# A change to a kernel

A Trainium2 kernel in raw Bass. Each change is traced through the code before it is run; then its result is given, and at the end why.

## The inputs

From the reference program:

~~~python
kernel_name = 'mk_flamingo_gated_d4_seqx_r4_61c94e'
~~~

The reference program's inputs, by name, type and shape:

~~~text
x: float32 [2, 1024, 256]
ctx_1024: float32 [2, 154, 256]
mask_BxS2_bk0: bool [2, 154]
g_xattn: float32 [4]
g_ffn: float32 [4]
L0_xattn_w_q: float32 [256, 256]
L0_xattn_w_k: float32 [256, 256]
L0_xattn_w_v: float32 [256, 256]
L0_ffn_Wr: float32 [256, 8]
L0_ffn_W1: float32 [8, 256, 1024]
L0_ffn_b1: float32 [8, 1024]
L0_ffn_W2: float32 [8, 1024, 256]
L0_ffn_b2: float32 [8, 256]
L1_xattn_ln_x_g: float32 [256]
L1_xattn_ln_x_b: float32 [256]
L1_xattn_ln_l_g: float32 [256]
L1_xattn_ln_l_b: float32 [256]
L1_xattn_q_gamma: float32 [64]
L1_xattn_k_gamma: float32 [64]
L1_xattn_W_q: float32 [256, 256]
L1_xattn_W_kv: float32 [256, 512]
L1_xattn_W_out: float32 [256, 256]
L1_xattn_b_out: float32 [256]
L1_ffn_W1: float32 [8, 256, 512]
L1_ffn_b1: float32 [8, 512]
L1_ffn_W3: float32 [8, 256, 512]
L1_ffn_b3: float32 [8, 512]
L1_ffn_W2: float32 [8, 512, 256]
L1_ffn_b2: float32 [8, 256]
L1_ffn_Wg: float32 [256, 8]
L1_ffn_bg: float32 [8]
L1_ffn_Wf: float32 [256, 256]
L1_ffn_bf: float32 [256]
L2_xattn_w_sim: float32 [768]
L2_xattn_b_sim: float32 [1]
L2_xattn_W_qv: float32 [1024, 256]
L2_xattn_b_qv: float32 [256]
L2_ffn_gate_w: float32 [8, 256]
L2_ffn_gate_b: float32 [8]
L2_ffn_rms_w: float32 [8]
L2_ffn_w1: float32 [8, 256, 512]
L2_ffn_b1: float32 [8, 512]
L2_ffn_w2: float32 [8, 512, 256]
L2_ffn_b2: float32 [8, 256]
L3_xattn_ln_g: float32 [256]
L3_xattn_ln_b: float32 [256]
L3_xattn_Wq: float32 [256, 1024]
L3_xattn_Wkv: float32 [256, 2048]
L3_xattn_Wm: float32 [256, 1024]
L3_xattn_Wo: float32 [1024, 256]
L3_xattn_bo: float32 [256]
L3_ffn_wg: float32 [32, 256]
L3_ffn_w1: float32 [32, 256, 256]
L3_ffn_w2: float32 [32, 256, 256]
L3_ffn_w3: float32 [32, 256, 256]
L3_ffn_sw1: float32 [256, 256]
L3_ffn_sw2: float32 [256, 256]
L3_ffn_sw3: float32 [256, 256]
~~~

## The kernel

This version passes the check below. Parts that the changes do not touch are left out, as marked.

~~~python
from contextlib import ExitStack, contextmanager
import concourse.bass as bass
from concourse import mybir
F32 = mybir.dt.float32
F32R = mybir.dt.float32r
I32 = mybir.dt.int32
U32 = mybir.dt.uint32
ALU = mybir.AluOpType
ACT = mybir.ActivationFunctionType
AX = mybir.AxisListType
P = 128
BATCH, SEQ, D = 2, 1024, 256
# ... lines 13 to 16 left out
CTX = 154
CTX_REST = CTX - P
CHUNKS = ((0, P), (P, CTX_REST))
EPS = 1e-5
TURN_BANKS = 4
class Steps:
    def __init__(self, engine, sem, first=0):
        self.engine, self.sem, self.first, self.n = engine, sem, first, 0
# ... lines 25 to 27 left out
    def wait(self):
        self.n += 1
        self.engine.wait_ge(self.sem, self.first + self.n)
# ... lines 31 to 43 left out
    for _ in range(3):
# ... lines 45 to 47 left out
def row_statistics(dve, chip, sem, first, source):
    with dve.Fori(0, TILES // 4) as i:
        for u in range(4):
            dve.bn_stats(tile_of(chip.stats, i * 4 + u), tile_of(source, i * 4 + u)).then_inc(sem, 1)
# ... lines 52 to 79 left out
def turn_act(act, chip, s, psum, scale=None, bias=None):
# ... lines 81 to 91 left out
class TurnSemaphores:
    def __init__(self, sem, stage):
        self.staged, self.turned, self.turned_read = sem(f"{stage}_staged"), sem(f"{stage}_turned"), sem(f"{stage}_turned_read")
def scope(nc, stack, stage, clear=True):
    def sb(name, shape, dtype=F32):
        return stack.enter_context(nc.sbuf_tensor(f"{stage}_{name}", shape, dtype))
    def psum(name, shape, dtype=F32):
        return stack.enter_context(nc.psum_tensor(f"{stage}_{name}", shape, dtype))
    semaphores = []
    def sem(name):
        semaphores.append(nc.alloc_semaphore(name=f"{stage}_{name}"))
        return semaphores[-1]
# ... lines 104 to 110 left out
class Chip:
    def __init__(self, nc, stack):
        sb, _, _ = scope(nc, stack, "chip", clear=False)
        self.x = sb("x", [P, TILES, D])
        self.xt = sb("xt", [P, DC, TOKENS])
        self.stage = sb("stage", [P, 2, D])
        self.stats = sb("stats", [P, TILES, 6])
        self.mean = sb("mean", [P, TILES])
        self.inv_std = sb("inv_std", [P, TILES])
        self.small_a = sb("small_a", [P, TILES])
        self.small_b = sb("small_b", [P, TILES])
        self.small_c = sb("small_c", [P, TILES])
        self.shift = sb("shift", [P, TILES])
        self.xn = sb("xn", [P, TILES, D])
        self.before = sb("before", [P, P])
        self.ident = sb("ident", [P, P])
        self.ones = sb("ones", [P, P])
        self.gates = sb("gates", [P, 8])
        self.ctx = sb("ctx", [P, BATCH, 2, D])
        self.ctxt = sb("ctxt", [P, DC, BATCH * CTX])
def setup(nc, chip, I):
    with ExitStack() as stack:
        sb, psum, sem = scope(nc, stack, "setup")
# ... lines 134 to 178 left out
        sb, psum, sem = scope(nc, stack, "l0a")
# ... lines 180 to 361 left out
        yield engine.snap(g, min_val=1, max_val=max_tiles)
# ... lines 363 to 367 left out
def l0_ffn(nc, chip, I):
    E, F = 8, 1024
# ... lines 370 to 372 left out
    MAX_TILES = TILES + E - 1
# ... lines 374 to 376 left out
    with ExitStack() as stack:
        sb, psum, sem = scope(nc, stack, "l0f")
# ... lines 379 to 397 left out
        (loaded, b_loaded, b2_loaded, zeroed, cleared, constants, norm_steps, b1_turned, b1_kept, routed, exped, chose, ranked, route_steps,
         placed, scattered, x_loaded, x_turned, x_kept, h_done, h_kept, y_done, y_kept, y_stored, added, y_free, passed) = (sem(n) for n in (
# ... lines 400 to 406 left out
        def load_expert(engine, e, u):
            engine.dma_start(w1[:, u, :, :], expert(I["L0_ffn_W1"], e).rearrange("(c p) f -> p c f", p=P)).then_inc(w_loaded[u], 16)
            engine.dma_start(w2[:, u, :, :], expert(I["L0_ffn_W2"], e).rearrange("(c p) d -> p c d", p=P)).then_inc(w_loaded[u], 16)
# ... lines 410 to 451 left out
        def _(pe):
# ... lines 453 to 475 left out
            with pe.Fori(0, E // 2) as i:
                for u in range(2):
                    pe.wait_ge(w_loaded[u], i * 32 + 32)
                    pe.sem_inc(passed, 1)
# ... lines 480 to 493 left out
        def _(act):
# ... lines 495 to 501 left out
            def run_expert(e, u, reload):
# ... lines 503 to 508 left out
                if reload:
                    done = act.snap(g, min_val=1, max_val=MAX_TILES + 1)
                    act.wait_ge(y_done, done)
# ... lines 512 to 560 left out
def l1_ffn(nc, chip, I):
    E, F, K = 8, 512, 2
    FC = F // P
    MAX_TILES = K * TILES + E - 1
# ... lines 565 to 567 left out
    with ExitStack() as stack:
        sb, psum, sem = scope(nc, stack, "l1f")
# ... lines 570 to 592 left out
        (loaded, b_loaded, b2_loaded, zeroed, cleared, constants, norm_steps, b_turned, b_kept, routed, exped, chose, ranked,
         route_steps, placed, scattered, x_loaded, x_turned, x_kept, h_done, h3_kept, h13_kept, h_kept, y_done, y_kept,
         y_stored, y_free, passed, mix_steps, mixed_turned, mixed_kept, out_done, added) = (sem(n) for n in (
# ... lines 596 to 603 left out
        def add_output(dve, t):
            dve.wait_ge(out_done, t + 1)
            dve.scalar_tensor_tensor(chip.x[:, t, :], p_h[:, 2 + t % 2, 0:D], chip.gates[:, 5:6], chip.x[:, t, :],
                                     ALU.mult, ALU.add).then_inc(added, 1)
        def load_expert(engine, e, u):
            engine.dma_start(w1[:, u, :, :], expert(I["L1_ffn_W1"], e).rearrange("(c p) f -> p c f", p=P)).then_inc(w_loaded[u], 16)
            engine.dma_start(w3[:, u, :, :], expert(I["L1_ffn_W3"], e).rearrange("(c p) f -> p c f", p=P)).then_inc(w_loaded[u], 16)
            engine.dma_start(w2[:, u, :, :], expert(I["L1_ffn_W2"], e).rearrange("(c p) d -> p c d", p=P)).then_inc(w_loaded[u], 16)
# ... lines 612 to 659 left out
        def _(pe):
# ... lines 661 to 683 left out
            with pe.Fori(0, E // 2) as i:
                for u in range(2):
                    pe.wait_ge(w_loaded[u], i * 48 + 48)
                    pe.sem_inc(passed, 1)
# ... lines 688 to 720 left out
        def _(act):
# ... lines 722 to 728 left out
            def run_expert(e, u, reload):
                with tiles_of_expert(act, tile_counts, e, g, MAX_TILES) as at:
                    act.wait_ge(y_done, at)
                    for first, end in ((0, 2), (2, 3), (3, 4)):
                        act.wait_ge(h13_kept, at * 4 + end)
                        act.activation(hidden[:, first:end, :], h13[:, first:end, :], ACT.Silu).then_inc(h_kept, 1)
                if reload:
                    done = act.snap(g, min_val=1, max_val=MAX_TILES + 1)
                    act.wait_ge(y_done, done)
# ... lines 738 to 816 left out
def l2_attention(nc, chip, I):
    with ExitStack() as stack:
        sb, psum, sem = scope(nc, stack, "l2a")
# ... lines 820 to 851 left out
        def _(pe):
# ... lines 853 to 896 left out
            pe.wait_ge(kept, 2 + TILES)
# ... lines 898 to 942 left out
        def _(pool):
            pool.sem_inc(kept, 2)
            pool.sem_inc(xhq_kept, 1)
            with pool.Fori(0, BATCH_TILES) as i:
                for u in range(BATCH):
                    pool.wait_ge(staged, i * 2 + (u + 1))
                    pool.tensor_copy(tile_of(chip.xn, i + u * BATCH_TILES), chip.stage[:, u, :]).then_inc(kept, 1)
# ... lines 950 to 962 left out
        def _(dve):
# ... lines 964 to 972 left out
            def normalize(i):
                for u in range(BATCH):
                    t = i + u * BATCH_TILES
                    dve.wait_ge(kept, i * 2 + (u + 1))
# ... lines 977 to 1016 left out
def l2_ffn(nc, chip, I):
    E, F = 8, 512
    FC = F // P
    BLOCK = 512
    BLOCKS = TOKENS // BLOCK
    with ExitStack() as stack:
        sb, psum, sem = scope(nc, stack, "l2f")
# ... lines 1024 to 1030 left out
        best, root, weight, other = (sb(n, [P, TILES]) for n in ("best", "root", "weight", "other"))
# ... lines 1032 to 1039 left out
        w_hi_made, w_lo_made, x_hi_made, x_lo_made, lo_made, passed = (sem(n) for n in ("w_hi_made", "w_lo_made", "x_hi_made", "x_lo_made", "lo_made", "passed"))
# ... lines 1041 to 1047 left out
        def pairs(engine, run):
# ... lines 1049 to 1065 left out
        def _(pool):
            with pool.Fori(0, E // 2) as i:
                for u in range(2):
                    pool.wait_ge(w_loaded[u], i * 32 + 32)
                    pool.wait_ge(y_done, i * (4 * BLOCKS) + (2 * (u + 1) * BLOCKS + 1))
                    pool.sem_inc(passed, 1)
                    pool.tensor_copy(w_hi[:, u, :, :], w[:, u, :, :]).then_inc(w_hi_made, 1)
        @block.tensor
        def _(pe):
# ... lines 1075 to 1088 left out
            def run(i, more):
                first = more
                def make_hidden(n):
# ... lines 1092 to 1098 left out
                    for f in range(FC):
                        pe.wait_ge(h_kept, at * FC + (f + 1))
                        for c in range(DC):
                            columns = slice(c * F + f * P, c * F + (f + 1) * P)
# ... lines 1103 to 1127 left out
        def _(act):
# ... lines 1129 to 1135 left out
            with act.Fori(0, E // 2) as i:
# ... lines 1137 to 1151 left out
        def _(dve):
# ... lines 1153 to 1173 left out
            inverse_root(dve, step, root[:], best[:], 1.0 / E, 1.1920929e-07, (weight[:], other[:]))
# ... lines 1175 to 1203 left out
            pairs(dve, run)
# ... lines 1205 to 1208 left out
            step(dve.tensor_scalar(other[:], weight[:], 1e-6, None, ALU.add))
            step(dve.reciprocal(other[:], other[:]))
            step(dve.tensor_tensor(weight[:], weight[:], other[:], ALU.mult))
            step(dve.tensor_scalar(weight[:], weight[:], chip.gates[:, 6:7], None, ALU.mult))
            with dve.Fori(0, TILES // 4) as i:
# ... lines 1214 to 1219 left out
KEY_CHUNKS = 10
BLOCK = 512
BLOCKS_PER_BATCH = SEQ // BLOCK
SLOTS_OF_UNIT = 2 * BLOCKS_PER_BATCH * KEY_CHUNKS
GROUPS = 4
# ... lines 1225 to 1230 stand in the diff
    if part == "kc":
        return slice(SEQ, KEYS)
    return slice(int(part[1]) * BLOCK, (int(part[1]) + 1) * BLOCK)
def head_rows(h):
    return (slice(0, HEAD), slice(HEAD, P)) if h == 0 else (slice(HEAD, P), slice(0, HEAD))
# ... lines 1236 to 1239 left out
class Uses:
    def __init__(self, names, done, read, maxima):
        self.names, self.done, self.read, self.maxima = names, done, read, maxima
    def bank(self, name):
        return self.names.index(name) % 2
    def done_with(self, name):
        return self.done + (self.names.index(name) + 1)
    def read_before(self, name):
        return self.read + self.names.index(name) // 2
    def read_with(self, name):
        return self.read + (self.names.index(name) // 2 + 1)
class Attention:
# ... lines 1252 to 1258 stand in the diff
        self.q2 = sb("q2", [P, 2, 2, SEQ], F32R)
        self.k1 = sb("k1", [P, 2, 2, KEYS], F32R)
        self.k2 = sb("k2", [P, 2, 2, KEYS], F32R)
        self.v = sb("v", [P, 2, KEY_CHUNKS, 2, HEAD + 1], F32R if split else F32)
        self.pt = sb("pt", [P, 4, BLOCK])
        if split:
            self.v_lo = sb("v_lo", [P, 2, KEY_CHUNKS, 2, HEAD + 1], F32R)
            self.pt_hi, self.pt_lo = sb("pt_hi", [P, self.pt_slots, BLOCK], F32R), sb("pt_lo", [P, self.pt_slots, BLOCK], F32R)
            self.v_kept, self.lo_made = sem("v_kept"), sem("lo_made")
        self.maxima = sb("maxima", [P, 16])
        self.minus = sb("minus", [8, 8])
        self.out = sb("out", [P, 2, BLOCK])
        self.totals = sb("totals", [P, BLOCK // P])
        self.inverse = sb("inverse", [1, BLOCK])
        self.shared = sb("shared", [P, BLOCK])
        self.out_t = sb("out_t", [P, 2, SEQ]) if out_t is None else out_t
        self.banks = banks = psum("banks", [P, 6, 512])
        self.s_bank, self.st_bank, self.o_bank = banks[:, 0:3, :], banks[:, 3:5, :], banks[:, 5, :]
# ... lines 1277 to 1283 stand in the diff
        self.spread_done, self.ot_done, self.passed = sem("spread_done"), sem("ot_done"), sem("passed")
        self.parts = Q_PARTS + V_PARTS if projected else ()
        self.first_order = list(self.parts + ("nA", "nB"))
        if projected:
            self.order = list(Q_PARTS + V_PARTS + FIRST_OUT + ("nA",) + LAST_OUT + ("nB",))
        else:
            self.order = list(FIRST_OUT + ("nA",) + LAST_OUT + ("nB",))
        self.prologue = Uses(self.first_order, 0, 0, 0)
    def uses_before(self, unit):
        first, each = len(self.first_order), len(self.order)
        return unit * each + first, unit * (each // 2) + first // 2
    def cycle(self, unit):
        done, read = self.uses_before(unit)
# ... lines 1297 to 1309 stand in the diff
def attention_prepare(pool, chip, a):
    ones = lambda ap: pool.memset(ap.bitcast(F32), 1.0).then_inc(a.prepared, 1)
    zeros = lambda ap: pool.memset(ap.bitcast(F32), 0.0).then_inc(a.prepared, 1)
    ones(a.k2[HEAD:HEAD + 8, :, 0, :])
    zeros(a.k2[0:HEAD, :, 1, :])
    zeros(a.q2[0:HEAD, :, 1, :])
    pool.wait_ge(a.prepared, 2)
    ones(a.k2[0:8, :, 1, :])
    ones(a.v[:, :, :, :, HEAD:HEAD + 1])
    if a.split:
# ... lines 1320 to 1325 stand in the diff
    bank = a.side[:, uses.bank(name), :]
    if not (isinstance(unit, int) and uses is a.prologue and uses.read_before(name) == 0):
        pe.wait_ge(a.side_read[uses.bank(name)], uses.read_before(name))
    if name[0] == "n":
        h = "AB".index(name[1])
        pe.wait_ge(a.maxed, uses.maxima + 8 * (h + 1))
        ins = pe.transpose(bank[0:8, 0:P], a.maxima[:, h * 8:h * 8 + 8], chip.ident[:])
    elif name[0] == "o":
        t = int(name[1])
        if t == 0:
            pe.wait_ge(a.ot_done, number(unit, -3) + 3)
            project.w_out_ready(pe, unit, u)
# ... lines 1338 to 1361 stand in the diff
def score_slot(n):
    return 8 + 2 * n if n < 8 else 23 + (n - 8) * 13 // 7
def side_slots(projected):
    at = {}
    if projected:
        for j, name in enumerate(Q_PARTS + V_PARTS):
            at[name] = 2 + j
    for j, name in enumerate(FIRST_OUT):
        at[name] = 14 + 2 * j
# ... lines 1371 to 1386 stand in the diff
            pe.wait_ge(a.lo_made, unit * SLOTS_OF_UNIT + (n + 1 + a.exp_slots))
        else:
            pe.wait_ge(a.exped, unit * SLOTS_OF_UNIT + (n + 1 + 2))
        if c == 0:
            pe.wait_ge(a.o_kept, number(unit, n // 10))
        slot = n % a.pt_slots
        parts = ((a.v, a.pt_hi), (a.v_lo, a.pt_hi), (a.v, a.pt_lo)) if a.split else ((a.v, a.pt),)
        for k, (v, pt) in enumerate(parts):
            ins = pe.matmul(a.o_bank[0:HEAD + 1, :], v[0:rows, u, c, h, :], pt[0:rows, slot, :],
                            start=c == 0 and k == 0, stop=c == KEY_CHUNKS - 1 and k == len(parts) - 1)
        ins.then_inc(a.pv_done, 1)
    for n in range(SLOTS_OF_UNIT):
        b, h, c = n // 20, (n // 10) % 2, n % 10
        row, rows = key_chunk(c)
        pe.wait_ge(a.exped, unit * SLOTS_OF_UNIT + (n + 1))
        queries = slice(b * BLOCK, (b + 1) * BLOCK)
        second = second_rows(h)
        pe.matmul(a.st_bank[0:rows, n % 2, :], a.k1[:, u, h, row:row + rows], a.q1[:, u, h, queries], start=True, stop=False)
        pe.matmul(a.st_bank[0:rows, n % 2, :], a.k2[second, u, h, row:row + rows], a.q2[second, u, h, queries],
# ... lines 1406 to 1420 stand in the diff
        b, h, c = n // 20, (n // 10) % 2, n % 10
        row, rows = key_chunk(c)
        act.wait_ge(a.pv_done, unit * SLOTS_OF_UNIT + (n + 1))
# ... lines 1424 to 1429 stand in the diff
            act.activation(a.pt_hi[0:rows, n % a.pt_slots, :], a.st_bank[0:rows, n % 2, :], ACT.Exp, bias=bias, scale=scale)
        act.activation(a.pt[0:rows, n % 4, :], a.st_bank[0:rows, n % 2, :], ACT.Exp, bias=bias, scale=scale).then_inc(a.exped, 1)
        if following:
            for name, slot in slots.items():
                if slot == n and name in uses.names:
# ... lines 1435 to 1447 stand in the diff
    if name[0] == "v":
        j = int(name[1])
        for c in (2 * j, 2 * j + 1):
# ... lines 1451 to 1453 left out
        ins.then_inc(a.v_kept if a.split else a.side_read[uses.bank(name)], 1)
        return
    to, columns = (a.q1 if name[0] == "q" else a.k1), part_columns(name)
    for h in range(2):
        hi, _ = head_rows(h)
        act.copy(to[hi, u, h, columns], bank[hi, 0:columns.stop - columns.start]).then_inc(a.hi_kept, 1)
def keep_part_dve(dve, a, uses, name, unit, u):
    bank = a.side[:, uses.bank(name), :]
    if name[0] == "n":
        h = "AB".index(name[1])
        dve.wait_ge(a.side_done, uses.done_with(name))
        dve.tensor_tensor(a.q2[extra_rows(h), u, h, :].rearrange("p (t q) -> p t q", q=P),
                          bank[0:8, 0:P].unsqueeze(1).to_broadcast([8, 8, P]), spread(a.minus[:], P), ALU.mult
                          ).then_inc(a.side_read[uses.bank(name)], 1)
        return
    if name[0] == "v" and a.split:
# ... lines 1470 to 1476 left out
        ins.then_inc(a.side_read[uses.bank(name)], 1)
    if name not in Q_PARTS:
        return
    columns = part_columns(name)
    dve.wait_ge(a.hi_kept, unit * 10 + 2 * (Q_PARTS.index(name) + 1))
    for h in range(2):
        hi, other = head_rows(h)
        source = a.q1 if name[0] == "q" else a.k1
        out = a.q2[hi, u, h, columns] if name[0] == "q" else a.k1[other, u, h, columns]
        ins = dve.tensor_tensor(out, bank[hi, 0:columns.stop - columns.start], source[hi, u, h, columns].bitcast(F32), ALU.subtract)
    ins.then_inc(a.side_read[uses.bank(name)], 1)
def add_output(dve, chip, a, uses, name, u):
    t = int(name[1]) + u * BATCH_TILES
    dve.wait_ge(a.side_done, uses.done_with(name))
    dve.scalar_tensor_tensor(chip.x[:, t, :], a.side[:, uses.bank(name), 0:D], a.gate, chip.x[:, t, :],
                             ALU.mult, ALU.add).then_inc(a.side_read[uses.bank(name)], 1)
def largest(dve, a, unit, n):
    banks = a.s_bank if unit is not None else a.first_banks[n % 2]
    dve.wait_ge(a.scored, (n + 1) if unit is None else unit * 16 + (n + 1))
    dve.tensor_reduce(a.maxima[:, n:n + 1], banks.rearrange("p a b -> p (a b)")[:, 0:KEYS], AX.X, ALU.max).then_inc(a.maxed, 1)
# ... lines 1497 to 1509 stand in the diff
            if project.dve is not None:
                project.dve(dve, unit + 1, 1 - u, n)
# ... lines 1512 to 1514 left out
        if a.split:
            slot, rows = n % a.pt_slots, key_chunk(n % 10)[1]
            dve.wait_ge(a.exped, unit * SLOTS_OF_UNIT + (n + 1 + 2))
# ... lines 1518 to 1527 left out
def invert_group(dve, a, k, g):
    dve.wait_ge(a.moved, k * 16 + 16)
    dve.reciprocal(a.totals[:], a.totals[:]).then_inc(a.inverted, 1)
def scale_group(pool, a, k, g, parity):
    pool.wait_ge(a.ot_done, k + 2)
    pool.wait_ge(a.returned, k * 16 + 16)
    pool.sem_inc(a.passed, 1)
    pool.partition_broadcast(a.shared[0:HEAD, :], a.inverse[:], channels=HEAD).then_inc(a.spread_done, 1)
    pool.wait_ge(a.spread_done, k + 2)
    pool.sem_inc(a.passed, 1)
# ... lines 1538 to 1553 stand in the diff
        extra("v4")
    move_totals(sp, a, number(unit, 1), 1)
    if extra is not None:
        extra("o7")
    move_totals(sp, a, number(unit, 2), 2)
def attention_start_act(act, chip, a):
    act.wait_ge(a.prepared, a.prepares)
# ... lines 1561 to 1563 left out
        ins = act.copy(a.out[HEAD:HEAD + 1, 1, n * P:(n + 1) * P], chip.ones[HEAD:HEAD + 1, :])
    ins.then_inc(a.o_kept, 1)
def attention_end(sp, dve, pool, a, last):
    k = number(last, 3)
    if sp is not None:
        move_totals(sp, a, k, 3)
    if dve is not None:
# ... lines 1571 to 1595 stand in the diff
        for m in range(8):
# ... lines 1597 to 1611 stand in the diff
    pool.tensor_tensor(chip.x[:], chip.x[:], gb.unsqueeze(1).to_broadcast([P, TILES, D]), ALU.add).then_inc(gb_made, 1)
def normalize_first_act(act, chip, sem, xn_made):
    act.wait_ge(sem, NORM_STEPS + 1)
# ... lines 1615 to 1626 left out
def l1_attention(nc, chip, I):
    PAIRS = 2
    INNER = 2 * HEAD * PAIRS
    HEADS = 2 * PAIRS
# ... lines 1631 to 1633 left out
    with ExitStack() as kept_stack:
        sb, _, sem = scope(nc, kept_stack, "l1a")
        k_t = sb("k_t", [P, PAIRS, BATCH * KEYS])
        v_all = sb("v_all", [P, TILES + CT, INNER])
        wo = sb("wo", [P, PAIRS, D])
# ... lines 1639 to 1643 left out
        with ExitStack() as stack:
            sb, psum, sem = scope(nc, stack, "l1p")
            w = sb("w", [P, DC, 3 * INNER])
            rows_in, columns = sb("rows_in", [10, P]), sb("columns", [P, 10])
# ... lines 1648 to 1654 left out
            banks, pt, pc = psum("banks", [P, 4, 512]), psum("pt", [P, 2, 512]), psum("pc", [P, 2, 512])
            pq, pv = banks[:, 0:2, :], banks[:, 2:4, :]
# ... lines 1657 to 1667 left out
            def _(sp):
                for k, name in enumerate(("ln_x_g", "ln_x_b", "ln_l_g", "ln_l_b")):
                    sp.dma_start(rows_in[2 * k:2 * k + 2, :], I["L1_xattn_" + name].rearrange("(c p) -> c p", p=P)).then_inc(loaded, 16)
                for k, name in enumerate(("q_gamma", "k_gamma")):
# ... lines 1672 to 1687 left out
            def _(pe):
# ... lines 1689 to 1691 left out
                for b in range(BATCH):
                    for c, (row, rows) in enumerate(CHUNKS):
# ... lines 1694 to 1697 left out
                turn_pe(pe, chip, turn, banks)
# ... lines 1699 to 1711 left out
                for t in range(TILES + CT):
# ... lines 1713 to 1716 left out
                    if t < TILES:
                        source, at, first = chip.xt, t * P, 0
                    else:
                        source, at, first = ctxn_t, (t - TILES) // 2 * CTX + CHUNKS[t % 2][0], INNER
# ... lines 1721 to 1736 left out
            def _(act):
                act.wait_ge(rows_turned, 1)
                act.copy(columns[:], pt[:, 0, 0:10]).then_inc(rows_kept, 1)
# ... lines 1740 to 1746 left out
                for k in range(CT):
# ... lines 1748 to 1750 left out
                    for c in range(DC):
                        ins = act.activation(ctxn_t[:, c, at:at + rows], pt[:, k % 2, c * P:c * P + rows], ACT.Identity,
                                             bias=columns[:, 2 + c:3 + c], scale=columns[:, c:c + 1])
# ... lines 1754 to 1762 left out
                for t in range(TILES + CT):
                    rows, bank = tile_rows(t), t % 2
                    act.wait_ge(qk_turned, t + 1)
                    if t < TILES:
                        b, at = t // BATCH_TILES, t % BATCH_TILES * P
                        act.mul(q_t[:, :, t * P:(t + 1) * P], pt[:, bank, 0:INNER].rearrange("p (j q) -> p j q", j=PAIRS),
                                columns[:, 8:9]).then_inc(q_kept, 1)
                    else:
                        b, at = (t - TILES) // 2, SEQ + CHUNKS[t % 2][0]
                    act.mul(k_t[:, :, b * KEYS + at:b * KEYS + at + rows],
                            pt[:, bank, INNER:2 * INNER].rearrange("p (j q) -> p j q", j=PAIRS)[:, :, 0:rows], columns[:, 9:10]
# ... lines 1774 to 1810 left out
        with ExitStack() as stack:
            sb, psum, sem = scope(nc, stack, "l1a2")
            a = Attention(sb, psum, sem, projected=False, gate=chip.gates[:, 1:2],
                                  out_t=chip.xn[:, 0:8, :].rearrange("p (u t) d -> p u (t d)", u=2))
            lo_kept = sem("lo_kept")
            mask = Mask(row=mask_row, ones=mask_ones, columns=mask_columns)
            block = stack.enter_context(nc.Block())
            def source_of(name, pair, b):
                columns = part_columns(name)
                if name[0] == "q":
                    return q_t[:, pair, b * SEQ + columns.start:b * SEQ + columns.stop]
                return k_t[:, pair, b * KEYS + columns.start:b * KEYS + columns.stop]
            def keep_hi_act(act, unit, u, n):
                if 2 <= n < 7:
                    name = Q_PARTS[n - 2]
                    to = a.q1 if name[0] == "q" else a.k1
                    for h in range(2):
                        hi, _ = head_rows(h)
                        act.copy(to[hi, u, h, part_columns(name)], source_of(name, unit // 2, u)[hi]).then_inc(a.hi_kept, 1)
# ... lines 1830 to 1836 left out
            def keep_lo_dve(dve, unit, u, n):
# ... lines 1838 to 1840 left out
                dve.wait_ge(a.hi_kept, unit * 10 + 2 * (n - 1))
                for h in range(2):
                    hi, other = head_rows(h)
                    columns = part_columns(name)
                    hi_values = (a.q1 if name[0] == "q" else a.k1)[hi, u, h, columns].bitcast(F32)
                    out = a.q2[hi, u, h, columns] if name[0] == "q" else a.k1[other, u, h, columns]
# ... lines 1847 to 1853 stand in the diff
            @block.tensor
            def _(pe):
                pe.sem_inc(a.pv_done, a.pt_slots)
                pe.wait_ge(wo_loaded, 16)
                first_maxima_pe(pe, chip, a, project, mask)
# ... lines 1859 to 1866 stand in the diff
                for n in range(8):
                    keep_hi_act(act, 0, 0, n)
                attention_units(act, PAIRS, lambda unit, u, following: attention_act(
                    act, a, unit, u, uses_of(unit, following), SCALE, project, mask, following))
            @block.vector
            def _(dve):
                dve.wait_ge(a.prepared, a.prepares)
                for n in range(8):
                    keep_lo_dve(dve, 0, 0, n)
                first_maxima_dve(dve, a)
# ... lines 1877 to 1883 stand in the diff
                attention_prepare(pool, chip, a)
# ... lines 1885 to 1896 stand in the diff
    INNER = 2 * HEAD * PAIRS
    SCALE = HEAD ** -0.5
    with ExitStack() as stack:
        sb, psum, sem = scope(nc, stack, "l3a")
# ... lines 1901 to 1905 left out
        a = Attention(sb, psum, sem, projected=True, gate=chip.gates[:, 3:4], split=True)
# ... lines 1907 to 1910 left out
        def load_weights(sp, pair):
            for k, (name, at) in enumerate((("L3_xattn_Wq", 0), ("L3_xattn_Wkv", 0), ("L3_xattn_Wkv", INNER), ("L3_xattn_Wm", 0))):
                sp.dma_start(w[:, k, :, :], I[name].rearrange("(c p) n -> p c n", p=P)[:, :, bass.ds(pair * P + at, P)]).then_inc(w_loaded, 16)
        def load_w_out(sp, pair):
            sp.dma_start(wo[:], I["L3_xattn_Wo"][bass.ds(pair * P, P), :]).then_inc(wo_loaded, 16)
        def project_pe(pe, bank, name, unit, u):
            if name == "q0" and u == 0:
                first = isinstance(unit, int) and unit == 0
# ... lines 1919 to 1930 left out
            if name == "kc":
                out, source, at, k = bank[:, 0:CTX], chip.ctxt, u * CTX, 3
            else:
                out, source, at = bank[:, 0:BLOCK], chip.xt, base + int(name[1]) * BLOCK
            for c in range(DC):
                ins = pe.matmul(out, w[:, k, c, :], source[:, c, at:at + out.shape[1]], start=c == 0, stop=c == DC - 1)
# ... lines 1937 to 1943 stand in the diff
            sp.dma_start(ln_rows[0:DC, :], I["L3_xattn_ln_g"].rearrange("(c p) -> c p", p=P)).then_inc(loaded, 16)
            sp.dma_start(ln_rows[DC:2 * DC, :], I["L3_xattn_ln_b"].rearrange("(c p) -> c p", p=P)).then_inc(loaded, 16)
# ... lines 1946 to 1952 stand in the diff
                        return
# ... lines 1954 to 1968 stand in the diff
            pe.sem_inc(a.pv_done, a.pt_slots)
            pe.wait_ge(loaded, 48)
            pe.transpose(a.side[:, 0, 0:2 * DC], ln_rows[:], chip.ident[0:2 * DC, 0:2 * DC]).then_inc(ln_turned, 1)
            turn_pe(pe, chip, turn, a.banks)
            pe.wait_ge(turn.turned_read, TILES)
            pe.wait_ge(wo_loaded, 16)
            first_maxima_pe(pe, chip, a, project)
# ... lines 1976 to 1983 stand in the diff
            act.wait_ge(ln_turned, 1)
            act.copy(ln[:], a.side[:, 0, 0:2 * DC]).then_inc(ln_kept, 1)
            act.wait_ge(ln_kept, 1)
            normalize_first_act(act, chip, norm_steps, xn_made)
            turn_act(act, chip, turn, a.banks, scale=ln[:, 0:DC], bias=ln[:, DC:2 * DC])
            for name in a.parts:
                keep_part_act(act, a, a.prologue, name, 0, 0)
            attention_units(act, PAIRS, lambda unit, u, following: attention_act(
                act, a, unit, u, (a.cycle if following else a.last)(unit), SCALE, project, following=following))
        @block.vector
        def _(dve):
# ... lines 1995 to 1998 left out
            dve.wait_ge(a.prepared, a.prepares)
            dve.wait_ge(gb_made, 2)
            dve.sem_inc(a.lo_made, a.exp_slots)
            for name in a.parts:
                keep_part_dve(dve, a, a.prologue, name, 0, 0)
            first_maxima_dve(dve, a)
# ... lines 2005 to 2011 stand in the diff
            attention_prepare(pool, chip, a)
            add_bias_pool(pool, chip, xn_made, gb_made, gb[:])
            pool.wait_ge(gb_made, 2)
# ... lines 2015 to 2022 stand in the diff
    G, KEPT_GROUPS = 8, 4
    FC = F // P
    CAP = TOKENS * K * 5 // (E * 4)
    SLOTS_USED = E * CAP
    PIECES = ((0, P), (P, P), (2 * P, CAP - 2 * P))
# ... lines 2028 to 2032 left out
    with ExitStack() as stack:
        sb, psum, sem = scope(nc, stack, "l3f")
# ... lines 2035 to 2066 left out
        def slot_rows(slots, rows, e, u):
            last, n = PIECES[2]
            return ((slots[bass.ds(e * CAP, 2 * P), :].rearrange("(t p) d -> p t d", p=P), rows[:, u, 0:2, :]),
                    (slots[bass.ds(e * CAP + last, n), :], rows[0:n, u, 2, :]))
# ... lines 2071 to 2073 left out
        def experts(engine, run):
            with engine.Fori(0, E // 2 - 1) as i:
# ... lines 2076 to 2306 left out
        _, _, sem = scope(nc, stack, "store")
# ... lines 2308 to 2315 left out
        chip = Chip(nc, stack)
# ... lines 2317 to 2331 left out
    arrays, I = {}, {}
# ... lines 2333 to 2335 left out
        I[name] = nc.dram_tensor(f"in_{name}", a.shape, mybir.dt.from_np(a.dtype), kind="ExternalInput").ap()
# ... lines 2337 to 2340 left out
~~~

## The check

Each version is built for the chip and then run in the instruction-level simulator with its race detector on. The run must end, and the outputs must be finite and agree with the reference within bounds. A version can fail by a data race, a semaphore race, a deadlock, NaN or inf, wrong values, a read of memory that it has not written, or a refusal by the build. The simulator fills memory that was never written with NaN and refuses most reads of bytes that still belong to an earlier tile.

## Change 1, to the kernel above

~~~diff
--- before.py
+++ after.py
@@ -1225,6 +1225,7 @@
 Q_PARTS = ("q0", "q1", "k0", "k1", "kc")
 V_PARTS = ("v0", "v1", "v2", "v3", "v4")
 FIRST_OUT, LAST_OUT = ("o0", "o1", "o2", "o3"), ("o4", "o5", "o6", "o7")
+OWN_FIRST, OWN_LAST = ("e0", "e1", "e2", "e3"), ("e4", "e5", "e6", "e7")
 def key_chunk(c):
     return c * P, min(P, KEYS - c * P)
 def part_columns(part):
@@ -1252,7 +1253,7 @@
     def __init__(self, sb, psum, sem, projected, gate, split=False, out_t=None):
         self.gate, self.split = gate, split
         self.lag = 4 if split else 2
-        self.pt_slots = 6 if split else 4
+        self.pt_slots = 5 if split else 4
         self.exp_slots = 4
         self.prepares = 8 if split else 7
         self.q1 = sb("q1", [P, 2, 2, SEQ], F32R)
@@ -1277,7 +1278,8 @@
         self.first_banks = (banks[:, 0:3, :], banks[:, 3:6, :])
         self.side = psum("side", [P, 2, 512])
         self.side_read = [sem("side_read0"), sem("side_read1")]
-        self.prepared, self.side_done, self.hi_kept, self.dup_kept = sem("prepared"), sem("side_done"), sem("hi_kept"), sem("dup_kept")
+        self.prepared, self.side_done, self.hi_kept = sem("prepared"), sem("side_done"), sem("hi_kept")
+        self.q_doubled, self.k_doubled = sem("q_doubled"), sem("k_doubled")
         self.scored, self.maxed, self.st_done, self.exped = sem("scored"), sem("maxed"), sem("st_done"), sem("exped")
         self.pv_done, self.o_kept, self.moved = sem("pv_done"), sem("o_kept"), sem("moved")
         self.inverted, self.returned, self.row_returned = sem("inverted"), sem("returned"), sem("row_returned")
@@ -1297,13 +1299,14 @@
         return Uses(self.order, done, read, unit * 16 + 16)
     def last(self, unit):
         done, read = self.uses_before(unit)
-        return Uses(list(FIRST_OUT + LAST_OUT), done, read, 0)
+        return Uses(list(FIRST_OUT + LAST_OUT + OWN_FIRST), done, read, 0)
     def epilogue(self, unit):
         done, read = self.uses_before(unit)
-        return Uses(list(FIRST_OUT + LAST_OUT), done + 8, read + 4, 0)
+        return Uses(list(OWN_LAST), done + 12, read + 6, 0)
 class Projection:
-    def __init__(self, pe, act, dve, kept, w_out_ready, w_out):
-        self.pe, self.act, self.dve, self.kept, self.w_out_ready, self.w_out = pe, act, dve, kept, w_out_ready, w_out
+    def __init__(self, pe, act, dve, kept, keys_ready, w_out_ready, w_out):
+        self.pe, self.act, self.dve, self.kept, self.keys_ready = pe, act, dve, kept, keys_ready
+        self.w_out_ready, self.w_out = w_out_ready, w_out
 class Mask:
     def __init__(self, row, ones, columns):
         self.row, self.ones, self.columns = row, ones, columns
@@ -1320,6 +1323,8 @@
         zeros(a.v_lo[:, :, :, :, HEAD:HEAD + 1])
     zeros(a.out_t[:, 1, :])
     pool.tensor_scalar(a.minus[:], chip.ident[0:8, 0:8], -1.0, None, ALU.mult).then_inc(a.prepared, 1)
+def is_first(unit):
+    return isinstance(unit, int) and unit == 0
 def number(unit, g):
     return unit * GROUPS + (g + 1)
 def side_pe(pe, chip, a, uses, name, unit, u, project):
@@ -1338,24 +1343,30 @@
         if t == 4:
             pe.wait_ge(a.ot_done, number(unit, -1) + 3)
         ins = pe.matmul(bank[:, 0:D], a.out_t[:, 1 - u, t * P:(t + 1) * P], project.w_out(unit), start=True, stop=True)
+    elif name[0] == "e":
+        t = int(name[1])
+        if t % 4 == 0:
+            pe.wait_ge(a.ot_done, number(unit, 1 if t == 0 else 3) + 3)
+            project.w_out_ready(pe, unit + 1, 1 - u)
+        ins = pe.matmul(bank[:, 0:D], a.out_t[:, u, t * P:(t + 1) * P], project.w_out(unit + 1), start=True, stop=True)
     else:
         ins = project.pe(pe, bank, name, unit, u)
     ins.then_inc(a.side_done, 1)
-def scores_pe(pe, a, unit, u, n, mask):
+def scores_pe(pe, a, unit, u, n, mask, uses, project):
     h, t = n // 8, n % 8
-    hi, _ = head_rows(h)
     banks = a.s_bank if unit is not None else a.first_banks[n % 2]
     if n == 0:
-        pe.wait_ge(a.hi_kept, 10 if unit is None else unit * 10 + 10)
+        project.keys_ready(pe, 0 if unit is None else unit, uses)
+        pe.wait_ge(a.q_doubled, 64 if unit is None else unit * 64 + 64)
     if unit is not None:
         pe.wait_ge(a.maxed, unit * 16 + n)
     elif n >= 2:
         pe.wait_ge(a.maxed, n - 1)
-    lhs = a.q1[hi, u, h, t * P:(t + 1) * P]
+    lhs = a.q1[:, u, h, t * P:(t + 1) * P]
     for c in range(3):
         at, end = c * BLOCK, min((c + 1) * BLOCK, KEYS)
         masked = mask is not None and c == 2
-        ins = pe.matmul(banks[:, c, 0:end - at], lhs, a.k1[hi, u, h, at:end], start=True, stop=not masked)
+        ins = pe.matmul(banks[:, c, 0:end - at], lhs, a.k1[:, u, h, at:end], start=True, stop=not masked)
         if masked:
             ins = pe.matmul(banks[:, c, 0:end - at], mask.ones[0:1, :], mask.row[0:1, u * CTX:(u + 1) * CTX], start=False, stop=True)
     ins.then_inc(a.scored, 1)
@@ -1371,16 +1382,18 @@
     at["nA"], at["nB"] = 24, 38
     for j, name in enumerate(LAST_OUT):
         at[name] = 28 + 2 * j
+    for j, name in enumerate(OWN_FIRST):
+        at[name] = 36 + j
     return at
 def attention_pe(pe, chip, a, unit, u, uses, project, mask=None, following=True):
     slots = side_slots(bool(a.parts))
-    pe.wait_ge(a.dup_kept, unit * 10 + 10)
+    pe.wait_ge(a.k_doubled, unit * 96 + 96)
     before = uses.read
     for bank in range(2):
         pe.wait_ge(a.side_read[bank], before)
     if project.kept is not None:
         project.kept(pe, unit)
-    def multiply_values(n):
+    def multiply_values(unit, u, n):
         b, h, c = n // 20, (n // 10) % 2, n % 10
         row, rows = key_chunk(c)
         if a.split:
@@ -1406,15 +1419,18 @@
                   start=False, stop=True).then_inc(a.st_done, 1)
         for name, slot in slots.items():
             if slot == n and name in uses.names:
-                side_pe(pe, chip, a, uses, name, unit, u if name[0] == "o" else 1 - u, project)
+                side_pe(pe, chip, a, uses, name, unit, u if name[0] in "oe" else 1 - u, project)
         if following:
             for m in range(16):
                 if score_slot(m) == n:
-                    scores_pe(pe, a, unit + 1, 1 - u, m, mask)
+                    scores_pe(pe, a, unit + 1, 1 - u, m, mask, uses, project)
         if n >= a.lag:
-            multiply_values(n - a.lag)
-    for n in range(SLOTS_OF_UNIT - a.lag, SLOTS_OF_UNIT):
-        multiply_values(n)
+            multiply_values(unit, u, n - a.lag)
+        elif not is_first(unit):
+            multiply_values(unit - 1, 1 - u, SLOTS_OF_UNIT + n - a.lag)
+    if not following:
+        for n in range(SLOTS_OF_UNIT - a.lag, SLOTS_OF_UNIT):
+            multiply_values(unit, u, n)
 def attention_act(act, a, unit, u, uses, scale, project, mask=None, following=True):
     slots = side_slots(bool(a.parts))
     for n in range(SLOTS_OF_UNIT):
@@ -1424,6 +1440,8 @@
         act.wait_ge(a.st_done, unit * SLOTS_OF_UNIT + (n + 1))
         if n % 10 == a.lag and n > 10:
             keep_group(act, a, unit, n // 10 - 1)
+        if n == a.lag and not is_first(unit):
+            keep_group(act, a, unit - 1, GROUPS - 1)
         bias = mask.columns[0:rows, u * 2 + c - 8:u * 2 + c - 7] if mask is not None and c >= 8 else 0.0
         if a.split:
             act.wait_ge(a.lo_made, unit * SLOTS_OF_UNIT + (n + 1))
@@ -1435,13 +1453,14 @@
                     keep_part_act(act, a, uses, name, unit + 1, 1 - u)
             if project.act is not None:
                 project.act(act, unit + 1, 1 - u, n)
-    keep_group(act, a, unit, GROUPS - 1)
+    if not following:
+        keep_group(act, a, unit, GROUPS - 1)
 def keep_group(act, a, unit, g):
     act.wait_ge(a.pv_done, unit * SLOTS_OF_UNIT + (10 * (g + 1) + a.pt_slots))
     act.wait_ge(a.ot_done, number(unit, g) + 1)
     act.copy(a.out[0:HEAD + 1, g % 2, :], a.o_bank[0:HEAD + 1, :]).then_inc(a.o_kept, 1)
 def keep_part_act(act, a, uses, name, unit, u):
-    if name[0] in "no":
+    if name[0] in "noe":
         return
     bank = a.side[:, uses.bank(name), :]
     act.wait_ge(a.side_done, uses.done_with(name))
@@ -1497,13 +1516,14 @@
 def attention_dve(dve, chip, a, unit, u, uses, project, following=True):
     slots = side_slots(bool(a.parts))
     for n in range(SLOTS_OF_UNIT):
-        g, k = (3 if n < 10 else n // 10 - 1), number(unit, n // 10 - 1)
-        if n % 10 == (4 if n < 10 else 7 if a.split else 6):
-            invert_group(dve, a, k, g)
+        if n == 12:
+            invert_group(dve, a, number(unit, -1), 3)
+        if n > 10 and n % 10 == (7 if a.split else 6):
+            invert_group(dve, a, number(unit, n // 10 - 1), n // 10 - 1)
         for name, slot in slots.items():
             if slot == n and name in uses.names:
-                if name[0] == "o":
-                    add_output(dve, chip, a, uses, name, 1 - u)
+                if name[0] in "oe":
+                    add_output(dve, chip, a, uses, name, 1 - u if name[0] == "o" else u)
                 else:
                     keep_part_dve(dve, a, uses, name, unit + 1, 1 - u)
         if following:
@@ -1538,16 +1558,13 @@
     b, (hi, _) = g // 2, head_rows(g % 2)
     pool.tensor_tensor(a.out_t[hi, parity, b * BLOCK:(b + 1) * BLOCK], a.out[0:HEAD, g % 2, :], a.shared[0:HEAD, :],
                        ALU.mult).then_inc(a.ot_done, 1)
-def attention_pool(pool, a, unit, u, following=True):
+def attention_pool(pool, a, unit, u):
     scale_group(pool, a, number(unit, -1), 3, 1 - u)
-    if following:
-        pool.wait_ge(a.ot_done, number(unit, -1) + 3)
-        pool.sem_inc(a.passed, 1)
-        double_parts(pool, a, unit + 1, 1 - u)
-    pool.wait_ge(a.dup_kept, unit * 10 + (20 if following else 10))
     for g in range(GROUPS - 1):
         scale_group(pool, a, number(unit, g), g, u)
-def attention_sync(sp, a, unit, u, extra=None):
+def attention_sync(sp, a, unit, u, following=True, extra=None):
+    if following:
+        double_parts(sp, a, unit + 1, 1 - u)
     move_totals(sp, a, number(unit, -1), 3)
     move_totals(sp, a, number(unit, 0), 0)
     if extra is not None:
@@ -1571,25 +1588,23 @@
         invert_group(dve, a, k, 3)
     if pool is not None:
         scale_group(pool, a, k, 3, 1)
-def double_parts(pool, a, unit, u):
+def double_parts(sp, a, unit, u):
     for j, name in enumerate(Q_PARTS):
-        pool.wait_ge(a.hi_kept, unit * 10 + 2 * (j + 1))
-        pool.sem_inc(a.passed, 1)
+        sp.wait_ge(a.hi_kept, unit * 10 + 2 * (j + 1))
         columns = part_columns(name)
         for h in range(2):
             hi, other = head_rows(h)
             if name[0] == "q":
-                out, source = a.q1[other, u, h, columns], a.q1[hi, u, h, columns]
+                sp.dma_start(a.q1[other, u, h, columns].bitcast(F32), a.q1[hi, u, h, columns].bitcast(F32)).then_inc(a.q_doubled, 16)
             else:
-                out, source = a.k2[hi, u, h, columns], a.k1[hi, u, h, columns]
-            pool.tensor_copy(out, source.bitcast(F32)).then_inc(a.dup_kept, 1)
+                sp.dma_start(a.k2[hi, u, h, columns].bitcast(F32), a.k1[hi, u, h, columns].bitcast(F32)).then_inc(a.k_doubled, 16)
 def first_maxima_pe(pe, chip, a, project, mask=None):
     pe.wait_ge(a.prepared, a.prepares)
     for name in a.parts:
         side_pe(pe, chip, a, a.prologue, name, 0, 0, project)
     for h in range(2):
         for m in range(8):
-            scores_pe(pe, a, None, 0, 8 * h + m, mask)
+            scores_pe(pe, a, None, 0, 8 * h + m, mask, a.prologue, project)
         side_pe(pe, chip, a, a.prologue, "n" + "AB"[h], 0, 0, project)
 def first_maxima_dve(dve, a):
     for h in range(2):
@@ -1597,15 +1612,15 @@
             largest(dve, a, None, 8 * h + m)
         keep_part_dve(dve, a, a.prologue, "n" + "AB"[h], 0, 0)
 def attention_units(engine, pairs, cycle):
+    units = BATCH * pairs
+    cycle(0, 0, True)
     if pairs > 2:
-        with engine.Fori(0, pairs - 1) as i:
-            for u in range(BATCH):
-                cycle(i * BATCH + u, u, True)
-    else:
-        for u in range(BATCH):
-            cycle(u, u, True)
-    cycle(BATCH * (pairs - 1), 0, True)
-    cycle(BATCH * (pairs - 1) + 1, 1, False)
+        with engine.Fori(0, pairs - 2) as i:
+            cycle(i * BATCH + 1, 1, True)
+            cycle(i * BATCH + 2, 0, True)
+    cycle(units - 3, 1, True)
+    cycle(units - 2, 0, True)
+    cycle(units - 1, 1, False)
 def add_bias_pool(pool, chip, xn_made, gb_made, gb):
     pool.wait_ge(gb_made, 1)
     pool.wait_ge(xn_made, TILES)
@@ -1847,7 +1862,8 @@
                     ins = dve.tensor_tensor(out, source_of(name, unit // 2, u)[hi], hi_values, ALU.subtract)
                 ins.then_inc(lo_kept, 1)
             project = Projection(
-                pe=None, act=keep_hi_act, dve=keep_lo_dve, kept=lambda pe, unit: pe.wait_ge(lo_kept, unit * 5 + 5),
+                pe=None, act=keep_hi_act, dve=keep_lo_dve, kept=None,
+                keys_ready=lambda pe, unit, uses: pe.wait_ge(lo_kept, unit * 5 + 5),
                 w_out_ready=lambda pe, unit, u: None,
                 w_out=lambda unit: wo[:, max(unit - 1, 0) // 2, :])
             uses_of = lambda unit, following: (a.cycle if following else a.last)(unit)
@@ -1859,8 +1875,8 @@
                 attention_units(pe, PAIRS, lambda unit, u, following: attention_pe(
                     pe, chip, a, unit, u, uses_of(unit, following), project, mask, following))
                 last = BATCH * PAIRS - 1
-                for name in FIRST_OUT + LAST_OUT:
-                    side_pe(pe, chip, a, a.epilogue(last), name, last + 1, 0, project)
+                for name in OWN_LAST:
+                    side_pe(pe, chip, a, a.epilogue(last), name, last, 1, project)
             @block.scalar
             def _(act):
                 attention_start_act(act, chip, a)
@@ -1877,7 +1893,7 @@
                 attention_units(dve, PAIRS, lambda unit, u, following: attention_dve(
                     dve, chip, a, unit, u, uses_of(unit, following), project, following))
                 attention_end(None, dve, None, a, BATCH * PAIRS - 1)
-                for name in FIRST_OUT + LAST_OUT:
+                for name in OWN_LAST:
                     add_output(dve, chip, a, a.epilogue(BATCH * PAIRS - 1), name, 1)
             @block.gpsimd
             def _(pool):
@@ -1885,12 +1901,12 @@
                 pool.wait_ge(a.prepared, a.prepares)
                 pool.sem_inc(a.spread_done, 1)
                 pool.sem_inc(a.ot_done, 2)
-                double_parts(pool, a, 0, 0)
-                attention_units(pool, PAIRS, lambda unit, u, following: attention_pool(pool, a, unit, u, following))
+                attention_units(pool, PAIRS, lambda unit, u, following: attention_pool(pool, a, unit, u))
                 attention_end(None, None, pool, a, BATCH * PAIRS - 1)
             @block.sync
             def _(sp):
-                attention_units(sp, PAIRS, lambda unit, u, following: attention_sync(sp, a, unit, u))
+                double_parts(sp, a, 0, 0)
+                attention_units(sp, PAIRS, lambda unit, u, following: attention_sync(sp, a, unit, u, following))
                 attention_end(sp, None, None, a, BATCH * PAIRS - 1)
 def l3_attention(nc, chip, I):
     PAIRS = 8
@@ -1937,7 +1953,10 @@
             return ins
         def w_out_ready(pe, unit, u):
             pe.wait_ge(wo_loaded, unit * 8 + (16 + 8 * u))
-        project = Projection(pe=project_pe, act=None, dve=None, kept=None, w_out_ready=w_out_ready,
+        def keys_ready(pe, unit, uses):
+            for name in ("k1", "kc"):
+                pe.wait_ge(a.side_read[uses.bank(name)], uses.read_with(name))
+        project = Projection(pe=project_pe, act=None, dve=None, kept=None, keys_ready=keys_ready, w_out_ready=w_out_ready,
                                   w_out=lambda unit: wo[:])
         @block.sync
         def _(sp):
@@ -1946,7 +1965,7 @@
             sp.dma_start(gb[:], I["L3_xattn_bo"].partition_broadcast(P)).then_inc(loaded, 16)
             load_weights(sp, 0)
             load_w_out(sp, 0)
-            def cycle(unit, u, following, pair, following_pair):
+            def cycle(unit, u, following, pair):
                 uses = (a.cycle if following else a.last)(unit)
                 def extra(name):
                     if u == 1:
@@ -1954,15 +1973,18 @@
                     if name == "o7":
                         sp.wait_ge(a.side_done, uses.done_with("o7"))
                         load_w_out(sp, pair)
-                    elif following_pair:
+                    elif not (isinstance(pair, int) and pair == PAIRS - 1):
                         sp.wait_ge(a.side_done, uses.done_with("v4"))
                         load_weights(sp, pair + 1)
-                attention_sync(sp, a, unit, u, extra)
-            with sp.Fori(0, PAIRS - 1) as i:
-                for u in range(BATCH):
-                    cycle(i * BATCH + u, u, True, i, True)
-            cycle(BATCH * (PAIRS - 1), 0, True, PAIRS - 1, False)
-            cycle(BATCH * (PAIRS - 1) + 1, 1, False, PAIRS - 1, False)
+                attention_sync(sp, a, unit, u, following, extra)
+            double_parts(sp, a, 0, 0)
+            cycle(0, 0, True, 0)
+            with sp.Fori(0, PAIRS - 2) as i:
+                cycle(i * BATCH + 1, 1, True, None)
+                cycle(i * BATCH + 2, 0, True, i + 1)
+            cycle(BATCH * PAIRS - 3, 1, True, None)
+            cycle(BATCH * PAIRS - 2, 0, True, PAIRS - 1)
+            cycle(BATCH * PAIRS - 1, 1, False, None)
             attention_end(sp, None, None, a, BATCH * PAIRS - 1)
         @block.tensor
         def _(pe):
@@ -1976,8 +1998,8 @@
             attention_units(pe, PAIRS, lambda unit, u, following: attention_pe(
                 pe, chip, a, unit, u, (a.cycle if following else a.last)(unit), project, following=following))
             last = BATCH * PAIRS - 1
-            for name in FIRST_OUT + LAST_OUT:
-                side_pe(pe, chip, a, a.epilogue(last), name, last + 1, 0, project)
+            for name in OWN_LAST:
+                side_pe(pe, chip, a, a.epilogue(last), name, last, 1, project)
         @block.scalar
         def _(act):
             attention_start_act(act, chip, a)
@@ -2005,7 +2027,7 @@
             attention_units(dve, PAIRS, lambda unit, u, following: attention_dve(
                 dve, chip, a, unit, u, (a.cycle if following else a.last)(unit), project, following=following))
             attention_end(None, dve, None, a, BATCH * PAIRS - 1)
-            for name in FIRST_OUT + LAST_OUT:
+            for name in OWN_LAST:
                 add_output(dve, chip, a, a.epilogue(BATCH * PAIRS - 1), name, 1)
         @block.gpsimd
         def _(pool):
@@ -2015,8 +2037,7 @@
             pool.wait_ge(a.prepared, a.prepares)
             pool.sem_inc(a.spread_done, 1)
             pool.sem_inc(a.ot_done, 2)
-            double_parts(pool, a, 0, 0)
-            attention_units(pool, PAIRS, lambda unit, u, following: attention_pool(pool, a, unit, u, following=following))
+            attention_units(pool, PAIRS, lambda unit, u, following: attention_pool(pool, a, unit, u))
             attention_end(None, None, pool, a, BATCH * PAIRS - 1)
 def l3_ffn(nc, chip, I):
     E, F, K = 32, 256, 4
~~~

### Trace

1. Hunks in order.
- Names `e0`..`e7` added. `pt_slots` goes from 6 to 5 when split. `dup_kept` becomes `q_doubled` and `k_doubled`.
- `last` gains e0..e3. `epilogue` becomes e4..e7 at `done + 12, read + 6`. `Projection` gains `keys_ready`.
- `side_pe` gets an "e" branch. `scores_pe` reads all 128 rows of `q1` and `k1`.
- `attention_pe` carries the last `lag` value products into the next unit, and `attention_act` moves `keep_group(…, 3)` there too.
- DVE inverts the previous group 3 at n = 12. Pool no longer doubles; SP doubles by DMA.
- `attention_units` peels unit 0. L1 moves `lo_kept` to `keys_ready`. L3's sync cycle is re-cut to match.

2. `pt_slots` = 5. `slot = n % a.pt_slots` restarts each unit: 40 % 5 = 0, so carried products 36..39 sit in slots 1..4 and the next unit's exp 0 takes slot 0. ACT waits `pv_done >= unit*40 + (n+1)` with a prime of 5. At unit 1, n = 0 that is 41, so products 0..35 are finished and product 35 held slot 0. At n = 1 it is 42, product 36, issued at PE step 0. The non-split case has 4 slots and 40 % 4 = 0. Slot reuse is closed across the boundary.

3. Can carrying deadlock on the O bank? Split: PE steps 0..3 issue 36..39 of the earlier unit, and step 4 issues score-transpose 4 and then product 0, which waits `o_kept >= number(unit, 0)`. ACT at n = 4 waits `st_done` for 4 (already issued), then `keep_group(unit-1, 3)` waits `pv_done >= (unit-1)*40 + 45`, meaning product 39 finished at step 3. It increments `o_kept` and product 0 proceeds. Non-split: products 38 and 39 at steps 0 and 1, keep at n = 2. The last unit drains after its loop and ACT keeps after its own. No cycle here.

4. Does anything overwrite `v[:, 1-u]` before carried products read it? L3 projects v0 at slot 7, after step 3, and ACT copies only after that `side_done`; matmuls finish in program order by the Trainium skill's TensorE page. L1's value copy lies in left-out lines; ACT from n = 2 on is behind product 39, and nothing printed puts the copy earlier.

5. DMA doubling. Per unit: q0, q1 × 2 heads × 16 = 64; k0, k1, kc × 2 × 16 = 96. Waits are `unit*64+64` and `unit*96+96`, full totals, so no partial count is trusted. The Trainium skill's DMA page warns about two DMAs sharing a semaphore: could unit+1's increments fill unit's count? Unit+1's SP copies follow `hi_kept`, which ACT raises from n = 2 of `unit`, after `st_done` of that unit, after PE passed both waits for `unit`. They cannot mix.

6. DMA memory hazards. Destination `q1[other]`, `k2[hi]` of parity 1-u was last read by transposes of unit-1; ACT at n >= 2 has a `st_done` of the current unit, so those are finished before `hi_kept`. Source `q1[hi]`, `k1[hi]` is rewritten by ACT two units later, again behind `st_done`, which is behind PE's doubled waits. Both hazards close.

7. DMA legality. Source and destination are both `.bitcast(F32)`, so there is no cast, which the DMA page reserves for GpSimd. Shapes are 64 × 512 or 64 × 154 with unit step; only the `q1` copies move between partition halves. Does a float32r matmul accept such bytes? The values were rounded by ACT's write into `q1`; the kernel already fills `k2` through bitcast memsets. Finding: no printed rule refuses it.

8. `scores_pe` now reads `k1[other]`, the low part. L3's `keys_ready` waits `read_with("k1")` (index 3, bank 1, count 2) and `read_with("kc")` (index 4, bank 0, count 3, covering k0 at index 2). L1 waits `lo_kept >= unit*5+5`, all five parts. `q1[other]` is covered by `q_doubled`. The prologue passes unit None → 0 and `a.prologue`, whose indices match. The product is q_hi·(k_hi + k_lo), a sound maximum estimate.

9. Is PE step 8 reachable? It waits for kc, projected at slot 6 and kept by ACT and DVE at n = 6. SP doubles before `move_totals(…, 3)`, and DVE's new `invert_group` is at n = 12, so neither blocks it. SP's preceding `move_totals(unit-1, 2)` needs DVE n = 37 of the earlier unit. Group 3 of unit-1 then moves, and DVE n = 12 finds it. ACT n = 24 needs its scaling, PE o4 at 28 too. Unit 0's dummy group k = 0 follows the same path, with `o_kept` primed by `attention_start_act`.

10. Own outputs. Last unit: o0..o7 are indices 0..7, e0..e3 indices 8..11 at slots 36..39, after o7 at 34. e0 waits `ot_done >= number(unit,1)+3`, the value after group 1 is scaled; group 1 is inverted at DVE 27 (26 in L1). e2 needs e0 read, done at DVE 36. Epilogue e4 is index 0, bank 0, after e3 on bank 1; it waits group 3. Operands are `out_t[:, 1, …]`, added to tiles t + 8. L1 weights: `w_out(4)` gives (4-1)//2 = 1, the right pair.

11. L3 weights: e0 waits 16*8 + 16 = 144; loads are 1 + 8 at 16 each = 144. Units 0, 2..12, 14 carry pairs 0, i+1, 7. Weight prefetch at i = 5 loads pair 7, and unit 14 skips it. u = 1 passes None and returns first. Unit coverage: 0, then 1..12, then 13, 14, 15; with two pairs 0, 1, 2, 3.

12. Removed pool waits: the `ot_done` and `dup_kept` waits guarded doubling, which is gone. `scale_group` still begins with `ot_done >= k+2` and `returned`. `a.out` reuse: `keep_group` waits `number+1`, meaning group k-2 scaled, on every path including the moved one.

13. Weighing: no fault was followed to a failure. The riskiest new access is the SP copy into `q1[other]` read by full-height score matmuls, closed by `pe.wait_ge(a.q_doubled, …)`. What remains is L1's unseen value copy and builder treatment of float32r bytes. A pass is expected.

Verdict before the run: it passes the check (chance of passing: 84 in 100).

### Result

The version passed the check. It also gave the right result on a Trainium2 chip.

## Why change 1 passed

A near version failed with a data race:

~~~text
RaceCondition: Single-core race (core 0)
WRITE(l3a_pt_hi) without proper synchronization with prior op READ(l3a_pt_hi) which is PE instruction #5765, but this WRITE is only synchronized with PE instructions through #5763.
Prior Instruction I-11051 :  PE Matmult out=[dt.float32@l3a_banks_set+2560:[[3072, 65], [1, 512]]] in=[dt.float32r@l3a_pt_hi_set:[[3072, 128], [1, 512]], dt.float32r@l3a_v_lo_set+845:[[2600, 128], [1, 65]]] start_tensor_calc=False stop_tensor_calc=False tile_size=(128, 128) tile_position=(0, 0) 
[cut]
~~~

From that version to this one:

~~~diff
--- before.py
+++ after.py
@@ -1254,5 +1254,5 @@
         self.gate, self.split = gate, split
         self.lag = 4 if split else 2
-        self.pt_slots = 6 if split else 4
+        self.pt_slots = 5 if split else 4
         self.exp_slots = 4
         self.prepares = 8 if split else 7
~~~

The riskiest place is the probability ring once the last `lag` value products run inside the next unit. Slots are `n % a.pt_slots`, restarting each unit, while `pv_done` is primed with `a.pt_slots` and ACT waits for `unit*40 + (n+1)`. That wait proves only that the product `pt_slots` places back is finished, so for it alone to cover a slot's last reader across the boundary the ring must divide 40.

With 5 slots, 40 % 5 = 0. Exp 0 of unit 1 waits for 41, which means 36 finished products, 0 to 35. Product 35 was the last reader of slot 0, and carried products 36 to 39 use slots 1 to 4.

With 6 slots, the same wait proves only 35 products, 0 to 34, while product 36 reads slot 0. The message agrees. `l3a_pt_hi_set` with no offset is slot 0, and `v_lo` offset 845 = 13 × 65 gives u 0, chunk 6, head 1, which is product 36. The write is synchronized through #5763, likely the transposed-score matmul behind `st_done`; the read is #5765. The writing exp is not named, but is likely exp 0 of the next unit.

The deciding rule, that with products carried over and slot numbers restarting the ring must divide `SLOTS_OF_UNIT` for the `pv_done` wait alone to cover a slot's last reader, comes from the code's arithmetic, and the message fits it. L1 keeps 4 slots, and 40 % 4 = 0.

The trace in hindsight. The forecast was right. Step 2 decided it: 40 % 5 = 0, a count of 41 less the prime of 5 leaves 36 products, and carried products take slots 1 to 4. Those numbers recount correctly, and it is the same line the near version breaks. Step 4 rested partly on left-out lines for L1's value copy, and step 7 on a guess about float32r bytes moved by DMA. The pass settles both doubts for the checker. The correct chip result shows the DMA bytes were usable in that run.

To carry over. When work of one cycle is carried into the next while slot numbers restart from zero, check that the ring size divides the cycle's count. Then check that the first wait of the new cycle covers the actual last reader of slot 0.
